# A change to a kernel

A Trainium2 kernel in Tile for eight cores. Each change is traced through the code before it is run; then its result is given, and at the end why.

## The inputs

From the reference program:

~~~python
kernel_name = 'mk_adaln_d1_jaxref_r2_9c056e'
~~~

The reference program's inputs, by name, type and shape, before any split over the cores:

~~~text
L0_attn_x: bfloat16 [8, 1024, 512]
L0_attn_wq: bfloat16 [4, 512, 128]
L0_attn_wk: bfloat16 [4, 512, 128]
L0_attn_wv: bfloat16 [4, 512, 128]
L0_attn_wo: bfloat16 [512, 512]
L0_ffn_W1: bfloat16 [512, 2048]
L0_ffn_b1: bfloat16 [2048]
L0_ffn_W2: bfloat16 [2048, 512]
L0_ffn_b2: bfloat16 [512]
L0_c: bfloat16 [8, 512]
L0_wmod: bfloat16 [512, 3072]
~~~

## The kernel

This version passes the check below. Parts that the changes do not touch are left out, as marked.

~~~python
import numpy as np
import ml_dtypes
from concourse import bass, mybir
from concourse.libnrt import (
    PhysicalAddress,
    get_dma_mask_from_physical,
    logical_to_physical_core_id,
)
AF = mybir.ActivationFunctionType
ALU = mybir.AluOpType
AX = mybir.AxisListType
BF = mybir.dt.bfloat16
F32 = mybir.dt.float32
I32 = mybir.dt.int32
P = 128
T, D, NH, DH, INTER = 1024, 512, 4, 128, 2048
RC_LO, RC_HI = 1e-25, 1e20
NT = T // P
ALL = ("core_a", "core_b", "hbm")
POOL = mybir.EngineType.Pool
PE = mybir.EngineType.PE
ACT = mybir.EngineType.Activation
DVE = mybir.EngineType.DVE
SP = mybir.EngineType.SP
def input_shard_spec():
    return {"L0_attn_x": (ALL, None, None), "L0_c": (ALL, None)}
def _rope_tables():
    half = 32
    dims = np.arange(half, dtype=np.float32)
    freqs = np.power(np.float32(10000.0), -dims / np.float32(half)).astype(np.float32)
    rad = np.arange(T, dtype=np.float32)[None, :] * freqs[:, None]
    tab = np.stack([np.cos(rad), np.sin(rad)], axis=1)
    tab = np.tile(tab, (4, 1, 1))
    return np.ascontiguousarray(tab.astype(ml_dtypes.bfloat16))
def kernel(tc, ins, outs):
    nc = tc.nc
    x_in, c_in = ins["L0_attn_x"], ins["L0_c"]
    out = outs[0]
    tab_dram = nc.inline_tensor(_rope_tables(), name="rope_tab")
    per = tc.sbuf_pool(name="per", bufs=1)
    psum = tc.psum_pool(name="psum", bufs=1)
    with per as per, psum as psum:
        def pt(shape, dt, tag, bufs, name=None):
            return psum.tile(shape, dt, tag=tag, bufs=bufs, name=name or tag)
        def mm_tile():
            return pt([P, 512], F32, "mm", 5)
        x_sb = per.tile([P, NT, D], BF, name="x_sb")
        wo_sb = per.tile([P, NH, D], BF, name="wo_sb")
        w1_sb = per.tile([P, 4, INTER], BF, name="w1_sb")
        w2_sb = per.tile([P, 16, D], BF, name="w2_sb")
        b1_raw = per.tile([P, 16], BF, name="b1_raw")
        b1_sb = per.tile([P, 16], F32, name="b1_sb")
        b2_sb = per.tile([P, D], BF, name="b2_sb")
        ident = per.tile([P, P], BF, name="ident")
        ones = per.tile([P, P], BF, name="ones")
        modc = per.tile([P, 24], F32, name="modc")
        gaB = per.tile([P, D], BF, name="gaB")
        gbB = per.tile([P, D], BF, name="gbB")
        b2g = per.tile([P, D], F32, name="b2g")
        x1 = per.tile([P, NT, D], F32, name="x1")
        oT = per.tile([P, NH, T], BF, name="oT")
        out_sb = per.tile([P, NT, D], BF, name="out_sb")
        early = tc.sbuf_pool(name="early", bufs=1)
        with early as early:
            w_raw = early.tile([P, 2, NH, 4, DH], BF, tag="PT", bufs=2, name="w_raw")
            wk_raw, wq_raw = w_raw[:, 0], w_raw[:, 1]
            wv_raw = early.tile([P, NH, 4, DH], BF, name="wv_raw")
            wmod = [per.tile([P, 4, D], BF, tag="hT", bufs=2, name="wmod0"), early.tile([P, 4, D], BF, tag="PT", bufs=2, name="wmod1")]
            c_sb = early.tile([P, 4], BF, name="c_sb")
            tab = early.tile([P, 2, T], BF, name="tab")
            xv = x_in[0].rearrange("(t p) d -> p t d", p=P)
            wmv = ins["L0_wmod"].rearrange("(p k) n -> p k n", k=4)
            def load_w(raw, nm, eng):
                eng.dma_start(out=raw, in_=ins[nm].rearrange("h (p k) e -> p h k e", k=4))
            nc.sync.dma_start(out=x_sb[:, 0:1, :], in_=xv[:, 0:1, :])
            nc.sync.dma_start(out=c_sb[:], in_=c_in[0].rearrange("(p k) -> p k", k=4))
            nc.sync.dma_start(out=x_sb[:, 1:2, :], in_=xv[:, 1:2, :])
            nc.sync.dma_start(out=x_sb[:, 2:4, :], in_=xv[:, 2:4, :])
            nc.sync.dma_start(out=wmod[0][:], in_=wmv[:, :, 0:D])
            nc.sync.dma_start(out=wmod[1][:], in_=wmv[:, :, D : 2 * D])
            load_w(wv_raw[:], "L0_attn_wv", nc.sync)
            load_w(wk_raw, "L0_attn_wk", nc.sync)
            nc.sync.dma_start(out=tab[:, :, 0:512], in_=tab_dram[:, :, 0:512])
            nc.sync.dma_start(out=x_sb[:, 4:8, :], in_=xv[:, 4:8, :])
            load_w(wq_raw, "L0_attn_wq", nc.sync)
            nc.sync.dma_start(out=tab[:, :, 512:1024], in_=tab_dram[:, :, 512:1024])
            wmod2 = per.tile([P, 4, 4 * D], BF, tag="hT", bufs=2, name="wmod2")
            nc.sync.dma_start(out=wmod2[:], in_=wmv[:, :, 2 * D : 6 * D])
            nc.sync.dma_start(out=wo_sb[:], in_=ins["L0_attn_wo"].rearrange("(h p) n -> p h n", p=P))
            nc.sync.dma_start(out=b1_raw[:], in_=ins["L0_ffn_b1"].rearrange("(p m) -> p m", m=16))
            nc.sync.dma_start(out=b2_sb[:], in_=ins["L0_ffn_b2"][:].unsqueeze(0).broadcast_to([P, D]))
            nc.sync.dma_start(out=w1_sb[:], in_=ins["L0_ffn_W1"].rearrange("(k p) n -> p k n", p=P))
            nc.sync.dma_start(out=w2_sb[:], in_=ins["L0_ffn_W2"].rearrange("(p m) n -> p m n", m=16))
            nc.gpsimd.memset(ones[:], 1.0)
            nc.gpsimd.affine_select(
                out=ident[:], in_=ones[:], pattern=[[1, P]], compare_op=ALU.is_equal,
                fill=0.0, base=0, channel_multiplier=-1,
            )
            warm = per.tile([P, 512], BF, name="warm")
            nc.gpsimd.memset(warm[:], 1.0)
            eps = early.tile([P, 1], F32, name="eps")
            nc.vector.memset(eps[:], 1e-5)
            junk = early.tile([P, 2], F32, name="junk")
            def warm_up(n):
                mp = mm_tile()
                for _ in range(n):
                    nc.tensor.matmul(mp[:], lhsT=warm[:, 0:P], rhs=warm[:], start=True, stop=True)
            sc = early.tile([P, 4], F32, name="sc")
            sc2 = early.tile([P, 4, 2], BF, name="sc2")
            def silu_c():
                nc.gpsimd.tensor_scalar(out=sc[:], in0=sc[:], scalar1=1.0, scalar2=None, op0=ALU.add)
                nc.vector.reciprocal(out=sc[:], in_=sc[:])
                nc.gpsimd.tensor_tensor(out=sc[:], in0=c_sb[:], in1=sc[:], op=ALU.mult)
                nc.gpsimd.tensor_copy(out=sc2[:, :, 0], in_=sc[:])
                nc.gpsimd.tensor_tensor(out=sc2[:, :, 1], in0=sc[:], in1=sc2[:, :, 0], op=ALU.subtract)
            def mod_cols(mp, src, col0, strided, b0, nblk):
                for b in range(b0, b0 + nblk):
                    for k in range(4):
                        if strided:
                            lhsT = src[:, k, b % 4 : b % 4 + 4 * (P - 1) + 1 : 4]
                        else:
                            lhsT = src[:, k, col0 + b * P : col0 + (b + 1) * P]
                        nc.tensor.matmul(
                            mp[:, 2 * b : 2 * b + 2], lhsT=lhsT, rhs=sc2[:, k, :],
                            start=k == 0, stop=k == 3,
                        )
            def mod_reduce(mp, dst0, nblk):
                nc.vector.tensor_reduce(
                    out=modc[:, dst0 : dst0 + nblk],
                    in_=mp[:, 0 : 2 * nblk].rearrange("p (b two) -> p b two", two=2),
                    axis=AX.X, op=ALU.add,
                )
            def newton(var, v, y, a):
                nc.vector.tensor_scalar(out=v, in0=var, scalar1=1e-5, scalar2=None, op0=ALU.add)
                nc.vector.tensor_scalar(
                    out=y.bitcast(I32), in0=v.bitcast(I32), scalar1=1, scalar2=None, op0=ALU.logical_shift_right)
                nc.vector.tensor_scalar(
                    out=y.bitcast(I32), in0=y.bitcast(I32), scalar1=-1.0, scalar2=float(0x5F3759DF),
                    op0=ALU.mult, op1=ALU.add,
                )
                for _ in range(2):
                    nc.vector.scalar_tensor_tensor(out=a, in0=y, scalar=-0.5, in1=v, op0=ALU.mult, op1=ALU.mult)
                    nc.vector.tensor_tensor(out=a, in0=a, in1=y, op=ALU.mult)
                    nc.vector.scalar_tensor_tensor(out=y, in0=a, scalar=1.5, in1=y, op0=ALU.add, op1=ALU.mult)
            def ln_stats(pool, src_fn, n, tag):
                mv = pool.tile([P, n, 2], F32, tag=tag + "mv", bufs=2, name=tag + "mv")
                for i in range(n):
                    st = pool.tile([P, 6], F32, tag=tag + "st", bufs=4, name=tag + "st")
                    nc.vector.bn_stats(out=st[:], in_=src_fn(i))
                    nc.vector.bn_aggr(out=mv[:, i, :], in_=st[:])
                v = pool.tile([P, n], F32, tag=tag + "v", bufs=2, name=tag + "v")
                y = pool.tile([P, n], F32, tag=tag + "y", bufs=2, name=tag + "y")
                a = pool.tile([P, n], F32, tag=tag + "a", bufs=2, name=tag + "a")
                newton(mv[:, :, 1], v[:], y[:], a[:])
                return mv, y
            def ln_apply(dst, src, mv, y, i):
                nc.vector.tensor_scalar(
                    out=dst, in0=src, scalar1=mv[:, i, 0:1], scalar2=y[:, i : i + 1],
                    op0=ALU.subtract, op1=ALU.mult,
                )
            xnT = per.tile([P, 4, T], BF, tag="xh", bufs=1, name="xnT")
            QT = early.tile([P, NH, T], BF, name="QT")
            KT = early.tile([P, NH, T], BF, name="KT")
            V = early.tile([P, NT, NH, DH + 2], BF, name="V")
            nc.gpsimd.memset(V[:, :, :, DH : DH + 1], 1.0)
            xns1 = {}
            mv1 = early.tile([P, NT, 2], F32, name="mv1")
            sd1 = early.tile([P, NT], F32, name="sd1")
            rs1 = early.tile([P, NT], F32, name="rs1")
            nb1 = early.tile([P, NT], F32, name="nb1")
            for g in range(2):
                xns1[g] = [per.tile([P, D], BF, tag="xn2", bufs=4, name="xn") for _ in range(4)]
            st1 = {}
            def ln1_bn(t):
                st1[t] = early.tile([P, 6], F32, tag="l1st", bufs=4, name="l1st")
                nc.vector.bn_stats(out=st1[t][:], in_=x_sb[:, t, :])
            def ln1_ag(t):
                nc.vector.bn_aggr(out=mv1[:, t, :], in_=st1[t][:])
            def ln1_sd(t0, t1):
                nc.scalar.activation(sd1[:, t0:t1], mv1[:, t0:t1, 1], AF.Sqrt, bias=eps[:, 0:1])
            def ln1_rs(t0, t1):
                nc.vector.reciprocal(out=rs1[:, t0:t1], in_=sd1[:, t0:t1])
            def ln1_apply(t, by_act):
                dst = xns1[t // 4][t % 4][:]
                if by_act:
                    nc.scalar.activation(
                        dst, x_sb[:, t, :], AF.Identity, bias=nb1[:, t : t + 1], scale=rs1[:, t : t + 1])
                else:
                    nc.vector.tensor_scalar(
                        out=dst, in0=x_sb[:, t, :], scalar1=mv1[:, t, 0:1], scalar2=rs1[:, t : t + 1],
                        op0=ALU.subtract, op1=ALU.mult,
                    )
            def ln1_tps():
                return [pt([P, 2, 512], BF, "tr", 1), pt([P, 2, 512], BF, "mm", 5)]
            def ln1_transpose(g, tps, order=(0, 1, 2, 3)):
                for i in order:
                    for k in range(4):
                        nc.tensor.transpose(
                            tps[k // 2][:, k % 2, i * P : (i + 1) * P], xns1[g][i][:, k : k + 4 * (P - 1) + 1 : 4],
                            ident[:],
                        )
            def ln1_evac(g, tps, parts=1):
                w = 512 // parts
                for part in range(parts):
                    for kk in range(2):
                        for k2 in range(2):
                            k = kk * 2 + k2
                            c0 = part * w
                            dst = xnT[:, k, g * 512 + c0 : g * 512 + c0 + w]
                            src = tps[kk][:, k2, c0 : c0 + w]
                            if kk == 0:
                                nc.vector.tensor_scalar(
                                    out=dst, in0=src, scalar1=modc[:, 4 + k : 5 + k], scalar2=modc[:, k : k + 1],
                                    op0=ALU.mult, op1=ALU.add,
                                )
                            else:
                                nc.scalar.activation(
                                    dst, src, AF.Identity, bias=modc[:, k : k + 1], scale=modc[:, 4 + k : 5 + k])
            wk_s = early.tile([P, 4, 4, P], BF, name="wk_s")
            wq_s = early.tile([P, 4, 4, P], BF, name="wq_s")
            def reorder(dst, raw, eng):
                for s in range(2):
                    eng.tensor_copy(
                        out=dst[:, :, s, :].rearrange("p k (h e) -> p k h e", h=NH),
                        in_=raw[:, :, :, s * 32 : s * 32 + 32].rearrange("p h k e -> p k h e"),
                    )
                for s in range(2):
                    eng.tensor_copy(
                        out=dst[:, :, 2 + s, :].rearrange("p k (h e) -> p k h e", h=2),
                        in_=raw[:, 2 * s : 2 * s + 2, :, 64:128].rearrange("p h k e -> p k h e"),
                    )
            def rope(dst, eo, g):
                gs = slice(g * 512, (g + 1) * 512)
                e, o = eo
                cs, sn = tab[:, 0, gs], tab[:, 1, gs]
                pr = [early.tile([P, 512], BF, tag="pr%d" % j, bufs=2, name="pr") for j in range(4)]
                nc.vector.tensor_tensor(out=pr[0][:], in0=e[:], in1=cs, op=ALU.mult)
                nc.vector.tensor_tensor(out=pr[1][:], in0=o[:], in1=sn, op=ALU.mult)
                eng = nc.gpsimd if g == 0 else nc.vector
                eng.tensor_tensor(out=pr[2][:], in0=e[:], in1=sn, op=ALU.mult)
                nc.gpsimd.tensor_tensor(out=pr[3][:], in0=o[:], in1=cs, op=ALU.mult)
                for r, (a, b, op) in enumerate(((0, 1, ALU.subtract), (2, 3, ALU.add))):
                    for h in range(NH):
                        hs = slice(32 * h, 32 * h + 32)
                        nc.vector.tensor_tensor(
                            out=dst[32 * r : 32 * r + 32, h, gs], in0=pr[a][hs, :], in1=pr[b][hs, :], op=op)
            def qk_units(dst, w, g):
                gs = slice(g * 512, (g + 1) * 512)
                eo = []
                for s in range(4):
                    mp = mm_tile()
                    for k in range(4):
                        nc.tensor.matmul(mp[:], lhsT=w[:, k, s, :], rhs=xnT[:, k, gs], start=k == 0, stop=k == 3)
                    if s < 2:
                        t = early.tile([P, 512], BF, tag="eo%d" % s, bufs=2, name="eo")
                        nc.scalar.copy(t[:], mp[:])
                        eo.append(t)
                    else:
                        for h2 in range(2):
                            nc.scalar.copy(dst[64:128, 2 * (s - 2) + h2, gs], mp[64 * h2 : 64 * h2 + 64, :])
                    yield
                    if s == 1:
                        rope(dst, eo, g)
            def v_units(g):
                for t in range(4 * g, 4 * g + 4):
                    mp = mm_tile()
                    for k in range(4):
                        nc.tensor.matmul(
                            mp[:].rearrange("p (h e) -> p h e", h=NH), lhsT=xnT[:, k, t * P : (t + 1) * P],
                            rhs=wv_raw[:, :, k, :], start=k == 0, stop=k == 3,
                        )
                    nc.scalar.copy(V[:, t, :, 0:DH], mp[:].rearrange("p (h e) -> p h e", h=NH))
                    yield
            o_tiles = {}
            PTs = {}
            rcs = early.tile([P, 2 * NT * NH // 2], F32, name="rcs")
            okt = early.tile([P, NT * NH], F32, name="okt")
            okm = early.tile([P, 1], F32, name="okm")
            okb = early.tile([P, 1], BF, name="okb")
            flag = early.tile([1, 1], I32, name="flag")
            def safe_flag():
                nc.vector.tensor_scalar(out=okt[:], in0=rcs[:], scalar1=RC_LO, scalar2=None, op0=ALU.is_ge)
                nc.vector.scalar_tensor_tensor(
                    out=okt[:], in0=rcs[:], scalar=RC_HI, in1=okt[:], op0=ALU.is_le, op1=ALU.mult)
                nc.vector.tensor_reduce(out=okm[:], in_=okt[:], axis=AX.X, op=ALU.min)
                nc.vector.tensor_copy(out=okb[:], in_=okm[:])
            def safe_count():
                op = pt([P, 2, DH + 2], F32, "o", 2)
                nc.tensor.matmul(op[0:1, 0, 0:1], lhsT=okb[:], rhs=ones[:, 0:1], start=True, stop=True)
                nc.vector.tensor_scalar(
                    out=flag[:], in0=op[0:1, 0, 0:1], scalar1=P - 0.5, scalar2=None, op0=ALU.is_lt)
            def redo_with_true_max(mp_f21):
                fa = early.tile([P, 2, T], F32, tag="PT", bufs=2, name="fa")
                fb = early.tile([P, 2, T], BF, tag="PT", bufs=2, name="fb")
                sb, rel, pb, pbT = fa[:, 0, :], fa[:, 1, :], fb[:, 0, :], fb[:, 1, :]
                sm = early.tile([P, 12], F32, name="sm")
                row0, mx, rc, y, v, a = (sm[:, i : i + 1] for i in range(6))
                st, mv = sm[:, 6:12], early.tile([P, 2], F32, name="smv")
                o = o_tiles[0][:, 0, :]
                oTt = oT[:, :, 0:P]
                nc.gpsimd.iota(rel, pattern=[[1, T]], base=0, channel_multiplier=-1, allow_small_or_imprecise_dtypes=True)
                nc.vector.memset(row0, 0.0)
                with tc.For_i(0, NT, 1) as t:
                    ts = bass.ds(t * P, P)
                    t1 = bass.ds(t, 1)
                    with tc.For_i(0, NH, 1) as h:
                        h1 = bass.ds(h, 1)
                        nc.vector.tensor_scalar(
                            out=sb, in0=rel, scalar1=row0, scalar2=-1e30 * DH, op0=ALU.is_gt, op1=ALU.mult)
                        for c in range(2):
                            cs = slice(c * 512, (c + 1) * 512)
                            mp = pt([P, 512], F32, "o", 2)
                            nc.tensor.matmul(
                                mp[:].unsqueeze(1), lhsT=QT[:, h1, ts].rearrange("p a q -> p (a q)"), rhs=KT[:, h1, cs],
                                start=True, stop=True)
                            nc.vector.tensor_tensor(out=sb[:, cs], in0=sb[:, cs], in1=mp[:], op=ALU.add)
                        nc.vector.reduce_max(out=mx, in_=sb, axis=AX.X)
                        nc.vector.tensor_scalar(out=mx, in0=mx, scalar1=-1.0 / DH, scalar2=None, op0=ALU.mult)
                        nc.scalar.activation(pb, sb, AF.Exp, scale=1.0 / DH, bias=mx)
                        tp = pt([P, NT, P], BF, "tr", 1)
                        for j in range(NT):
                            nc.tensor.transpose(tp[:, j, :], pb[:, j * P : (j + 1) * P], ident[:])
                        nc.vector.tensor_copy(out=pbT, in_=tp[:].rearrange("p j q -> p (j q)"))
                        op = pt([P, 2, DH + 2], F32, "o", 2)
                        for j in range(NT):
                            nc.tensor.matmul(
                                op[:, 0:1, 0 : DH + 1], lhsT=pbT[:, j * P : (j + 1) * P], rhs=V[:, j, h1, 0 : DH + 1],
                                start=j == 0, stop=j == NT - 1,
                            )
# ... lines 330 to 372 left out
            def attn_s(g, h, after=None):
                PT = early.tile([P, NT, 512], BF, tag="PT", bufs=2, name="PT")
# ... lines 375 to 393 left out
            def attn_pv(g, h):
                PT = PTs[g, h]
# ... lines 396 to 441 left out
            def ln2_norm(g):
                mv, y = ln_stats(per, lambda i: x1[:, g * 4 + i, :], 4, "l2")
                xns2[g] = []
                for i in range(4):
                    xn = per.tile([P, D], BF, tag="xn2", bufs=4, name="xn2")
                    ln_apply(xn[:], x1[:, g * 4 + i, :], mv, y, i)
                    xns2[g].append(xn)
# ... lines 449 to 464 left out
            def ffn1_units(g):
                if g not in hTs:
                    hTs[g] = per.tile([P, 16, 512], BF, tag="hT", bufs=2, name="hT")
# ... lines 468 to 482 left out
            f2_psum = {}
            def ffn2_units(t, c0, c1):
                hT = hTs[t // 4]
                i = t % 4
                mp = mm_tile()
                f2_psum[t] = mp
                for m in range(16):
                    nc.tensor.matmul(
                        mp[:, 0 : c1 - c0], lhsT=hT[:, m, i * P : (i + 1) * P], rhs=w2_sb[:, m, c0:c1],
                        start=m == 0, stop=m == 15,
                    )
                    if m % 4 == 3 and m < 15:
                        yield
                nc.vector.tensor_tensor(
                    out=out_sb[:, t, c0:c1], in0=mp[:, 0 : c1 - c0], in1=x1[:, t, c0:c1], op=ALU.add)
                yield
            def gate_prep(col0, nm):
                g = early.tile([P, 4], F32, tag="gt", bufs=2, name="gt")
                m = early.tile([P, 4], F32, tag="gm", bufs=2, name="gm")
                src = modc[:, col0 : col0 + 4]
                nc.vector.scalar_tensor_tensor(out=m[:], in0=src, scalar=-1.0, in1=src, op0=ALU.mult, op1=ALU.max)
                nc.vector.tensor_scalar(out=m[:], in0=m[:], scalar1=0.25, scalar2=None, op0=ALU.max)
                nc.vector.tensor_scalar(out=g[:], in0=src, scalar1=0.0, scalar2=2.0, op0=ALU.is_ge, op1=ALU.mult)
                nc.vector.scalar_tensor_tensor(out=g[:], in0=g[:], scalar=-1.0, in1=m[:], op0=ALU.add, op1=ALU.mult)
                dg = early.tile([P, 4, P], BF, tag="dg", bufs=2, name="dg")
                for kk in range(4):
                    nc.vector.tensor_scalar(
                        out=dg[:, kk, :], in0=ident[:], scalar1=g[:, kk : kk + 1], scalar2=None, op0=ALU.mult)
                return dg
            def gate_unit(dg, dst):
                mp = mm_tile()
                nc.tensor.matmul(
                    mp[:], lhsT=ones[:], rhs=dg[:].rearrange("p k e -> p (k e)"), start=True, stop=True)
                nc.scalar.copy(dst[:], mp[:])
                yield
            def run(*gens):
                for g in gens:
                    for _ in g:
                        pass
            def chain(*gens):
                for g in gens:
                    yield from g
            def take(gen, n):
                for _ in range(n):
                    next(gen)
                    yield
            def merge(main, fill, ratio, acc=0.0):
                for _ in main:
                    acc += ratio
                    while acc >= 1.0:
                        next(fill, None)
                        acc -= 1.0
            def attn_units(g, after=None, before_last=None):
                prev = None
                for h in range(NH):
                    pv = attn_pv(g, prev) if prev is not None else iter(())
                    for _ in attn_s(g, h, after):
                        next(pv, None)
                        yield
                    for _ in pv:
                        yield
                    prev = h
                if before_last is not None:
                    before_last()
                yield from attn_pv(g, prev)
            def w2_scale(m, eng):
                eng.tensor_tensor(out=w2_sb[:, m, :], in0=w2_sb[:, m, :], in1=gbB[:], op=ALU.mult)
            def add_b2g(t):
                nc.gpsimd.tensor_tensor(out=x1[:, t, :], in0=x1[:, t, :], in1=b2g[:], op=ALU.add)
            h2T = per.tile([P, 4, T], BF, tag="xh", bufs=1, name="h2T")
            o_tiles[0] = early.tile([P, 4, D], BF, name="o0")
            o_tiles[1] = early.tile([P, 4, D], BF, name="o1")
            with tc.manual_schedule(engines={PE, ACT, DVE, POOL}):
                nc.scalar.activation(junk[:, 0:1], eps[:], AF.Exp)
                nc.scalar.activation(sc[:], c_sb[:], AF.Exp, scale=-1.0)
                nc.scalar.activation(junk[:, 1:2], eps[:], AF.Sqrt)
                warm_up(13)
                ln1_bn(0)
                silu_c()
                ln1_bn(1)
                ln1_ag(0)
                ln1_ag(1)
                ln1_bn(2)
                ln1_sd(0, 2)
                ln1_bn(3)
                ln1_rs(0, 2)
                ln1_ag(2)
                nc.vector.scalar_tensor_tensor(
                    out=nb1[:, 0:2], in0=mv1[:, 0:2, 0], scalar=-1.0, in1=rs1[:, 0:2], op0=ALU.mult, op1=ALU.mult)
                ln1_ag(3)
                ln1_sd(2, 4)
                ln1_apply(0, True)
                ln1_apply(1, False)
                ln1_rs(2, 4)
                ln1_apply(2, False)
                ln1_apply(3, False)
                mp = mm_tile()
                tps = ln1_tps()
                mod_cols(mp, wmod[0], 0, True, 0, 4)
                ln1_transpose(0, tps, (1, 0))
                mod_cols(mp, wmod[1], 0, True, 4, 4)
                ln1_transpose(0, tps, (2, 3))
                warm_up(2)
                nc.scalar.activation(junk[:, 0:1], junk[:, 0:1], AF.Exp)
                mod_reduce(mp, 0, 8)
                nc.vector.tensor_scalar(out=modc[:, 4:8], in0=modc[:, 4:8], scalar1=1.0, scalar2=None, op0=ALU.add)
                ln1_evac(0, tps, 2)
                reorder(wk_s, wk_raw, nc.vector)
                run(v_units(0))
                for t in range(4, 8):
                    ln1_bn(t)
                for t in range(4, 8):
                    ln1_ag(t)
            with tc.manual_schedule(engines={PE, POOL}):
                reorder(wq_s, wq_raw, nc.gpsimd)
                newton(mv1[:, 4:8, 1], sd1[:, 4:8], rs1[:, 4:8], nb1[:, 4:8])
                for t in range(4, 8):
                    ln1_apply(t, False)
                run(qk_units(KT, wk_s, 0))
                q0 = qk_units(QT, wq_s, 0)
                next(q0)
                next(q0)
                tps = ln1_tps()
                ln1_transpose(1, tps)
                ln1_evac(1, tps)
                run(q0)
                mp = mm_tile()
                mod_cols(mp, wmod2, 0, False, 0, 16)
                k1 = qk_units(KT, wk_s, 1)
                next(k1)
                next(k1)
                dgs = {}
                def prep():
                    mod_reduce(mp, 8, 16)
                    nc.vector.tensor_scalar(
                        out=modc[:, 16:20], in0=modc[:, 16:20], scalar1=1.0, scalar2=None, op0=ALU.add)
                    dgs["a"] = gate_prep(8, "ga")
                    dgs["b"] = gate_prep(20, "gb")
                    return
                    yield
                def gate_units():
                    yield from gate_unit(dgs["a"], gaB)
                    for h in range(NH):
                        nc.vector.tensor_tensor(out=wo_sb[:, h, :], in0=wo_sb[:, h, :], in1=gaB[:], op=ALU.mult)
                    yield from gate_unit(dgs["b"], gbB)
                    nc.gpsimd.tensor_copy(out=b1_sb[:], in_=b1_raw[:])
                    nc.gpsimd.tensor_tensor(out=b2g[:], in0=b2_sb[:], in1=gbB[:], op=ALU.mult)
                v1 = v_units(1)
                kq1 = chain(k1, prep(), qk_units(QT, wq_s, 1), take(v1, 1), gate_units(), v1)
                merge(attn_units(0, None, lambda: next(kq1)), kq1, 7 / 20, 0.7)
                def after(h):
                    for m in range(2 * h, 2 * h + 2):
                        w2_scale(m, nc.gpsimd)
                a1 = attn_units(1, after)
                for n in (1, 1, 1):
                    for _ in range(n):
                        next(kq1, None)
                    next(a1)
                    if n == 1:
                        next(a1)
                ao = attn_out_units(0)
                next(ao)
                next(kq1, None)
                next(a1)
                run(kq1)
                merge(ao, a1, 1.0)
                ln2_norm(0)
                for _ in range(16):
                    next(a1, None)
                merge(ln2_units(0), a1, 4.0)
                f0 = ffn1_units(0)
# ... lines 654 to 667 left out
                unsafe = nc.values_load(
                    flag[0:1, 0:1], min_val=0, max_val=1,
                    skip_runtime_bounds_check_because="the flag is the result of a comparison, 0 or 1",
                )
                run(f0)
                f20 = ffn2_units(0, 0, D)
                f21 = ffn2_units(1, 0, D)
# ... lines 675 to 680 left out
                next(f21)
                run(l2)
                next(f21)
                for t in range(4, NT):
                    add_b2g(t)
            with tc.If(unsafe != 0, preferred_fallthrough_block=False):
                redo_with_true_max(f2_psum[1])
        late = tc.sbuf_pool(name="late", bufs=1)
        with late as late:
            gath = late.tile([P, NT, 7, D], BF, name="gath")
            chunks = [(t, 0, 512) for t in range(5)] + [(t, c, c + 256) for t in range(5, 8) for c in (0, 256)]
            with tc.collective(
                replica_groups=[list(range(8))], shared_outs=[gath[:]], sems=len(chunks)
            ) as cc:
                ov = out.rearrange("b (t p) d -> p t b d", p=P)
# ... lines 696 to 701 left out
                def send(ci):
                    t, c0, c1 = chunks[ci]
                    for arm in tc.SwitchCoreId([POOL, SP], n=256):
                        lg = arm.logical
                        r = lg % 8
                        if r == 0:
                            nc.sync.dma_start(out=ov[:, t, 0, c0:c1], in_=out_sb[:, t, c0:c1])
                            if ci == 0:
                                cc.wait_entry_barrier(synchronizes=[])
                            cc.wait_inc(cc.sems[ci], n_arr, acquire=[gath[:, t, :, c0:c1]])
                            nc.sync.dma_start(out=ov[:, t, 1:8, c0:c1], in_=gath[:, t, :, c0:c1])
                        else:
# ... lines 714 to 732 left out
~~~

## The check

Each version is built for the chip and then run in the instruction-level simulator with its race detector on. The run must end, and the outputs must be finite and agree with the reference within bounds. A version can fail by a data race, a semaphore race, a deadlock, NaN or inf, wrong values, a read of memory that it has not written, or a refusal by the build. The simulator fills memory that was never written with NaN and refuses most reads of bytes that still belong to an earlier tile. Tile gives a tile its slot at its first write; tiles of one tag take their slots in the order in which the code first writes them, while other ready work may be reordered; a deadlock over slots is found when the kernel is built. The race detector takes semaphore waits and drains, with what follows from them, as order. Queue order serves between TensorE's matmuls and transposes, except in the row-tile case below; on another engine it does not order a compute instruction's write after an earlier compute instruction's read, whatever the distance. It also counts as data races, when nothing orders them, two engines on one PSUM bank and 32-partition quadrant, reads included; two matmuls from different row tiles of one tiling mode into one bank and quadrant; and two Pool instructions in which different Q7 cores both read or both write the same 16 partitions, the cores being counted from each operand's start partition. A wait on an engine's compute instruction covers its earlier compute instructions. Most reads of SBUF or PSUM bytes last written under another tensor's name are refused, padding included.

## Change 1, to the kernel above

~~~diff
--- before.py
+++ after.py
@@ -23,7 +23,7 @@
 DVE = mybir.EngineType.DVE
 SP = mybir.EngineType.SP
 def input_shard_spec():
-    return {"L0_attn_x": (ALL, None, None), "L0_c": (ALL, None)}
+    return {"L0_attn_x": (ALL, None, None), "L0_c": (None, ALL), "L0_wmod": (ALL, None)}
 def _rope_tables():
     half = 32
     dims = np.arange(half, dtype=np.float32)
@@ -65,39 +65,43 @@
             w_raw = early.tile([P, 2, NH, 4, DH], BF, tag="PT", bufs=2, name="w_raw")
             wk_raw, wq_raw = w_raw[:, 0], w_raw[:, 1]
             wv_raw = early.tile([P, NH, 4, DH], BF, name="wv_raw")
-            wmod = [per.tile([P, 4, D], BF, tag="hT", bufs=2, name="wmod0"), early.tile([P, 4, D], BF, tag="PT", bufs=2, name="wmod1")]
-            c_sb = early.tile([P, 4], BF, name="c_sb")
+            R = D // 8
+            wmod = per.tile([R, 6 * D], BF, tag="hT", bufs=2, name="wmod")
+            c_sb = early.tile([R, 8], BF, name="c_sb")
+            part = [early.tile([P, 8, nb], F32, name="part%d" % nb) for nb in (8, 16)]
+            got = [early.tile([P, 8, nb], F32, name="got%d" % nb) for nb in (8, 16)]
             tab = early.tile([P, 2, T], BF, name="tab")
             xv = x_in[0].rearrange("(t p) d -> p t d", p=P)
-            wmv = ins["L0_wmod"].rearrange("(p k) n -> p k n", k=4)
             def load_w(raw, nm, eng):
                 eng.dma_start(out=raw, in_=ins[nm].rearrange("h (p k) e -> p h k e", k=4))
+            mod_ps = pt([P, 512], F32, "o", 2)
+            nc.scalar.dma_start(out=c_sb[:], in_=c_in.rearrange("b p -> p b"))
             nc.sync.dma_start(out=x_sb[:, 0:1, :], in_=xv[:, 0:1, :])
-            nc.sync.dma_start(out=c_sb[:], in_=c_in[0].rearrange("(p k) -> p k", k=4))
+            nc.sync.dma_start(out=wmod[:, 0 : 2 * D], in_=ins["L0_wmod"][:, 0 : 2 * D])
             nc.sync.dma_start(out=x_sb[:, 1:2, :], in_=xv[:, 1:2, :])
             nc.sync.dma_start(out=x_sb[:, 2:4, :], in_=xv[:, 2:4, :])
-            nc.sync.dma_start(out=wmod[0][:], in_=wmv[:, :, 0:D])
-            nc.sync.dma_start(out=wmod[1][:], in_=wmv[:, :, D : 2 * D])
-            load_w(wv_raw[:], "L0_attn_wv", nc.sync)
-            load_w(wk_raw, "L0_attn_wk", nc.sync)
-            nc.sync.dma_start(out=tab[:, :, 0:512], in_=tab_dram[:, :, 0:512])
-            nc.sync.dma_start(out=x_sb[:, 4:8, :], in_=xv[:, 4:8, :])
-            load_w(wq_raw, "L0_attn_wq", nc.sync)
-            nc.sync.dma_start(out=tab[:, :, 512:1024], in_=tab_dram[:, :, 512:1024])
-            wmod2 = per.tile([P, 4, 4 * D], BF, tag="hT", bufs=2, name="wmod2")
-            nc.sync.dma_start(out=wmod2[:], in_=wmv[:, :, 2 * D : 6 * D])
-            nc.sync.dma_start(out=wo_sb[:], in_=ins["L0_attn_wo"].rearrange("(h p) n -> p h n", p=P))
-            nc.sync.dma_start(out=b1_raw[:], in_=ins["L0_ffn_b1"].rearrange("(p m) -> p m", m=16))
-            nc.sync.dma_start(out=b2_sb[:], in_=ins["L0_ffn_b2"][:].unsqueeze(0).broadcast_to([P, D]))
-            nc.sync.dma_start(out=w1_sb[:], in_=ins["L0_ffn_W1"].rearrange("(k p) n -> p k n", p=P))
-            nc.sync.dma_start(out=w2_sb[:], in_=ins["L0_ffn_W2"].rearrange("(p m) n -> p m n", m=16))
+            nc.sync.dma_start(out=wmod[:, 2 * D : 6 * D], in_=ins["L0_wmod"][:, 2 * D : 6 * D])
+            def more_loads():
+                wv = ins["L0_attn_wv"].rearrange("h (p k) e -> p h k e", k=4)
+                nc.sync.dma_start(out=wv_raw[:, 0:2], in_=wv[:, 0:2])
+                nc.sync.dma_start(out=wv_raw[:, 2:4], in_=wv[:, 2:4])
+                load_w(wk_raw, "L0_attn_wk", nc.sync)
+                nc.sync.dma_start(out=tab[:, :, 0:512], in_=tab_dram[:, :, 0:512])
+                nc.sync.dma_start(out=x_sb[:, 4:8, :], in_=xv[:, 4:8, :])
+                load_w(wq_raw, "L0_attn_wq", nc.sync)
+                nc.sync.dma_start(out=tab[:, :, 512:1024], in_=tab_dram[:, :, 512:1024])
+                nc.sync.dma_start(out=wo_sb[:], in_=ins["L0_attn_wo"].rearrange("(h p) n -> p h n", p=P))
+                nc.sync.dma_start(out=b1_raw[:], in_=ins["L0_ffn_b1"].rearrange("(p m) -> p m", m=16))
+                nc.sync.dma_start(out=b2_sb[:], in_=ins["L0_ffn_b2"][:].unsqueeze(0).broadcast_to([P, D]))
+                nc.sync.dma_start(out=w1_sb[:], in_=ins["L0_ffn_W1"].rearrange("(k p) n -> p k n", p=P))
+                nc.sync.dma_start(out=w2_sb[:], in_=ins["L0_ffn_W2"].rearrange("(p m) n -> p m n", m=16))
             nc.gpsimd.memset(ones[:], 1.0)
             nc.gpsimd.affine_select(
                 out=ident[:], in_=ones[:], pattern=[[1, P]], compare_op=ALU.is_equal,
                 fill=0.0, base=0, channel_multiplier=-1,
             )
             warm = per.tile([P, 512], BF, name="warm")
-            nc.gpsimd.memset(warm[:], 1.0)
+            nc.vector.memset(warm[:], 1.0)
             eps = early.tile([P, 1], F32, name="eps")
             nc.vector.memset(eps[:], 1e-5)
             junk = early.tile([P, 2], F32, name="junk")
@@ -105,31 +109,42 @@
                 mp = mm_tile()
                 for _ in range(n):
                     nc.tensor.matmul(mp[:], lhsT=warm[:, 0:P], rhs=warm[:], start=True, stop=True)
-            sc = early.tile([P, 4], F32, name="sc")
-            sc2 = early.tile([P, 4, 2], BF, name="sc2")
+            sc = early.tile([R, 8], F32, name="sc")
+            sc2 = early.tile([R, 8, 2], BF, name="sc2")
             def silu_c():
-                nc.gpsimd.tensor_scalar(out=sc[:], in0=sc[:], scalar1=1.0, scalar2=None, op0=ALU.add)
+                nc.vector.tensor_scalar(out=sc[:], in0=sc[:], scalar1=1.0, scalar2=None, op0=ALU.add)
                 nc.vector.reciprocal(out=sc[:], in_=sc[:])
                 nc.gpsimd.tensor_tensor(out=sc[:], in0=c_sb[:], in1=sc[:], op=ALU.mult)
                 nc.gpsimd.tensor_copy(out=sc2[:, :, 0], in_=sc[:])
                 nc.gpsimd.tensor_tensor(out=sc2[:, :, 1], in0=sc[:], in1=sc2[:, :, 0], op=ALU.subtract)
-            def mod_cols(mp, src, col0, strided, b0, nblk):
+            def mod_cols(b0, nblk):
                 for b in range(b0, b0 + nblk):
-                    for k in range(4):
-                        if strided:
-                            lhsT = src[:, k, b % 4 : b % 4 + 4 * (P - 1) + 1 : 4]
-                        else:
-                            lhsT = src[:, k, col0 + b * P : col0 + (b + 1) * P]
-                        nc.tensor.matmul(
-                            mp[:, 2 * b : 2 * b + 2], lhsT=lhsT, rhs=sc2[:, k, :],
-                            start=k == 0, stop=k == 3,
-                        )
-            def mod_reduce(mp, dst0, nblk):
+                    if b < 8:
+                        c0 = (b // 4) * D + b % 4
+                        lhsT = wmod[:, c0 : c0 + 4 * (P - 1) + 1 : 4]
+                    else:
+                        lhsT = wmod[:, b * P : (b + 1) * P]
+                    nc.tensor.matmul(
+                        mod_ps[:, 16 * b : 16 * b + 16], lhsT=lhsT, rhs=sc2[:].rearrange("p s two -> p (s two)"),
+                        start=True, stop=True,
+                    )
+            def mod_send(cx, i):
+                b0, nblk = (0, 8) if i == 0 else (8, 16)
                 nc.vector.tensor_reduce(
-                    out=modc[:, dst0 : dst0 + nblk],
-                    in_=mp[:, 0 : 2 * nblk].rearrange("p (b two) -> p b two", two=2),
+                    out=part[i][:].rearrange("p s b -> p b s"),
+                    in_=mod_ps[:, 16 * b0 : 16 * (b0 + nblk)].rearrange("p (b s two) -> p b s two", s=8, two=2),
                     axis=AX.X, op=ALU.add,
                 )
+                inc = cx.remote_dma_broadcast_einops(
+                    got[i][:], part[i][:], remote_sem=cx.sems[i], rearrange="R p S b -> S p R b")
+                cx.wait_inc(cx.sems[i], inc, acquire=[got[i][:]])
+            def mod_sum(i):
+                b0, nblk = (0, 8) if i == 0 else (8, 16)
+                nc.vector.tensor_reduce(
+                    out=modc[:, b0 : b0 + nblk], in_=got[i][:].rearrange("p r b -> p b r"), axis=AX.X, op=ALU.add)
+                sc0 = 4 if i == 0 else 16
+                nc.vector.tensor_scalar(
+                    out=modc[:, sc0 : sc0 + 4], in0=modc[:, sc0 : sc0 + 4], scalar1=1.0, scalar2=None, op0=ALU.add)
             def newton(var, v, y, a):
                 nc.vector.tensor_scalar(out=v, in0=var, scalar1=1e-5, scalar2=None, op0=ALU.add)
                 nc.vector.tensor_scalar(
@@ -199,9 +214,9 @@
                             tps[k // 2][:, k % 2, i * P : (i + 1) * P], xns1[g][i][:, k : k + 4 * (P - 1) + 1 : 4],
                             ident[:],
                         )
-            def ln1_evac(g, tps, parts=1):
+            def ln1_evac(g, tps, parts=1, only=None):
                 w = 512 // parts
-                for part in range(parts):
+                for part in range(parts) if only is None else (only,):
                     for kk in range(2):
                         for k2 in range(2):
                             k = kk * 2 + k2
@@ -261,8 +276,20 @@
                     yield
                     if s == 1:
                         rope(dst, eo, g)
-            def v_units(g):
-                for t in range(4 * g, 4 * g + 4):
+            def v_by_halves(t0, n):
+                mps = [mm_tile() for _ in range(n)]
+                for hs in (slice(0, 2), slice(2, 4)):
+                    for i in range(n):
+                        t = t0 + i
+                        for k in range(4):
+                            nc.tensor.matmul(
+                                mps[i][:].rearrange("p (h e) -> p h e", h=NH)[:, hs, :],
+                                lhsT=xnT[:, k, t * P : (t + 1) * P], rhs=wv_raw[:, hs, k, :], start=k == 0, stop=k == 3,
+                            )
+                        if hs.start == 2:
+                            nc.scalar.copy(V[:, t, :, 0:DH], mps[i][:].rearrange("p (h e) -> p h e", h=NH))
+            def v_units(t0, t1):
+                for t in range(t0, t1):
                     mp = mm_tile()
                     for k in range(4):
                         nc.tensor.matmul(
@@ -552,43 +579,52 @@
             h2T = per.tile([P, 4, T], BF, tag="xh", bufs=1, name="h2T")
             o_tiles[0] = early.tile([P, 4, D], BF, name="o0")
             o_tiles[1] = early.tile([P, 4, D], BF, name="o1")
-            with tc.manual_schedule(engines={PE, ACT, DVE, POOL}):
+            with (
+                tc.collective(
+                    replica_groups=[list(range(8))], shared_outs=[got[0][:], got[1][:]], sems=2
+                ) as cx,
+                tc.manual_schedule(engines={PE, ACT, DVE, POOL}),
+            ):
                 nc.scalar.activation(junk[:, 0:1], eps[:], AF.Exp)
                 nc.scalar.activation(sc[:], c_sb[:], AF.Exp, scale=-1.0)
                 nc.scalar.activation(junk[:, 1:2], eps[:], AF.Sqrt)
-                warm_up(13)
+                warm_up(7)
+                silu_c()
                 ln1_bn(0)
-                silu_c()
+                mod_cols(0, 8)
+                nc.scalar.copy(wv_raw[0:1, 0, 0, 0:1], mod_ps[0:1, 0:1])
+                more_loads()
                 ln1_bn(1)
+                mod_send(cx, 0)
                 ln1_ag(0)
                 ln1_ag(1)
-                ln1_bn(2)
                 ln1_sd(0, 2)
-                ln1_bn(3)
                 ln1_rs(0, 2)
-                ln1_ag(2)
                 nc.vector.scalar_tensor_tensor(
                     out=nb1[:, 0:2], in0=mv1[:, 0:2, 0], scalar=-1.0, in1=rs1[:, 0:2], op0=ALU.mult, op1=ALU.mult)
+                ln1_apply(0, True)
+                ln1_apply(1, False)
+                warm_up(3)
+                mod_cols(8, 16)
+                tps = ln1_tps()
+                ln1_transpose(0, tps, (1, 0))
+                ln1_bn(2)
+                mod_sum(0)
+                ln1_evac(0, tps, 2, 0)
+                ln1_bn(3)
+                ln1_ag(2)
                 ln1_ag(3)
                 ln1_sd(2, 4)
-                ln1_apply(0, True)
-                ln1_apply(1, False)
                 ln1_rs(2, 4)
                 ln1_apply(2, False)
                 ln1_apply(3, False)
-                mp = mm_tile()
-                tps = ln1_tps()
-                mod_cols(mp, wmod[0], 0, True, 0, 4)
-                ln1_transpose(0, tps, (1, 0))
-                mod_cols(mp, wmod[1], 0, True, 4, 4)
+                v_by_halves(0, 2)
                 ln1_transpose(0, tps, (2, 3))
-                warm_up(2)
                 nc.scalar.activation(junk[:, 0:1], junk[:, 0:1], AF.Exp)
-                mod_reduce(mp, 0, 8)
-                nc.vector.tensor_scalar(out=modc[:, 4:8], in0=modc[:, 4:8], scalar1=1.0, scalar2=None, op0=ALU.add)
-                ln1_evac(0, tps, 2)
+                ln1_evac(0, tps, 2, 1)
+                mod_send(cx, 1)
                 reorder(wk_s, wk_raw, nc.vector)
-                run(v_units(0))
+                run(v_units(2, 4))
                 for t in range(4, 8):
                     ln1_bn(t)
                 for t in range(4, 8):
@@ -606,16 +642,12 @@
                 ln1_transpose(1, tps)
                 ln1_evac(1, tps)
                 run(q0)
-                mp = mm_tile()
-                mod_cols(mp, wmod2, 0, False, 0, 16)
                 k1 = qk_units(KT, wk_s, 1)
                 next(k1)
                 next(k1)
                 dgs = {}
                 def prep():
-                    mod_reduce(mp, 8, 16)
-                    nc.vector.tensor_scalar(
-                        out=modc[:, 16:20], in0=modc[:, 16:20], scalar1=1.0, scalar2=None, op0=ALU.add)
+                    mod_sum(1)
                     dgs["a"] = gate_prep(8, "ga")
                     dgs["b"] = gate_prep(20, "gb")
                     return
@@ -627,7 +659,7 @@
                     yield from gate_unit(dgs["b"], gbB)
                     nc.gpsimd.tensor_copy(out=b1_sb[:], in_=b1_raw[:])
                     nc.gpsimd.tensor_tensor(out=b2g[:], in0=b2_sb[:], in1=gbB[:], op=ALU.mult)
-                v1 = v_units(1)
+                v1 = v_units(4, 8)
                 kq1 = chain(k1, prep(), qk_units(QT, wq_s, 1), take(v1, 1), gate_units(), v1)
                 merge(attn_units(0, None, lambda: next(kq1)), kq1, 7 / 20, 0.7)
                 def after(h):
~~~

### Trace

1. Hunks in order.
- `input_shard_spec`: `L0_c` becomes sharded on dim 1, and `L0_wmod` is added, sharded on dim 0.
- Loads: one `wmod` [64, 3072] in tag "hT"; `c_sb` [64, 8]; new `part8/16` and `got8/16`; `mod_ps` in PSUM tag "o"; the weight loads move into `more_loads`; the `warm` memset moves to DVE.
- `silu_c`, `mod_cols`, `mod_send` and `mod_sum` are rewritten. `mod_send` uses `cx.sems[0..1]`.
- `ln1_evac` gains `only`; `v_by_halves` is new; `v_units` takes a range.
- First schedule block: wrapped in a collective `cx` and reordered.
- Second block: the old `mod_cols`/`mod_reduce` go, and `mod_sum(1)` comes in.

2. Shapes of the split product. Eight cores hold 512/8 = 64 rows each, so `R = D // 8` = 64 and the local `c` is (8, 64). `c_in.rearrange("b p -> p b")` gives [64, 8]. It is a 512-element strided load on the ACT queue, slow but within the descriptor limit. `wmod` row p and `c_sb` partition p are the same global row. Each matmul contracts K=64: lhsT [64,128], rhs [64,16], out [128,16]. Partial sums over 64 rows, added over 8 cores, give the full 512.

3. Column indices. b=0: c0=0, columns 0,4,..,508. b=5: c0=512+1=513, last column 513+508=1021. b=7: c0=515, last 1023, inside the first DMA's 0:1024. b=8: columns 1024:1152; b=23: 2944:3072. The old code took `wmod2` from column 2D=1024 with `b * P`, the same columns. Output columns end at 16*23+16 = 384, under the 512 fp32 of a bank.

4. Written-bits in `mod_ps`. Every matmul has `start=True, stop=True` and its own 16 columns. A later start clears bits over the bank, not data (the Trainium skill, PSUM page), and nothing accumulates afterwards. The earlier columns survive.

5. Does the exchange land in the right place? `part[i]` is [p, s, b], written through "p s b -> p b s" from "p (b s two) -> p b s two" reduced over `two`: [128, 8, 8] for i=0, [128, 16, 8] for i=1. The pattern "R p S b -> S p R b" sends source R's slice S to core S at `got[:, R, :]`. Core S then holds all eight partial sums for batch S, and `x_in` is sharded by batch. `mod_sum` reduces over r into `modc[:, 0:8]` or `modc[:, 8:24]`, then adds 1 to 4:8 or 16:20, the same columns as before. The hi/lo pair is kept and sums are fp32, so values match.

6. Who writes `got` before it is read? Only the remote DMAs, under that name. `mod_send` follows with `cx.wait_inc(cx.sems[i], inc, acquire=[got[i][:]])`, and `mod_sum(i)` reads afterwards through Tile's dependency. All eight R slices are filled, because every core sends. Each index has its own semaphore, used once, so increments of round 1 cannot meet the wait of round 0. No local tile precedes `got` in its slot: the names `got8` and `got16` differ, as do `part8` and `part16`.

7. Can a core be written before it is ready? `shared_outs=[got[0][:], got[1][:]]` declares the targets to the collective. The explicit `wait_entry_barrier` in `send` stands in the arm r == 0, whose printed lines send no remote data; the other arm is left out. Nothing in `cx` touches the `got` bytes before the remote writes, so an early arrival would have no local write to clash with. No race follows from the printed lines.

8. Cross-core cycle? Of data, send 0 needs `silu_c`, `wmod[:, 0:1024]`, `mod_cols(0, 8)` and the DVE reduction, all local. `mod_sum(0)` waits for every core's send 0. Send 1 comes after it on DVE, needing only round 0 and local work. Every core therefore sends before it waits for that round's data, in both rounds.

9. In-core order of the first block. PE: warm 7, mod 0-7, warm 3, mod 8-23, transposes 1,0, `v_by_halves`, transposes 2,3. ACT: `ln1_apply(0, True)`, evac part 0, `ln1_sd(2, 4)`, V copies, evac part 1. DVE: `mod_sum(0)`, evac part 0, then bn/ag 2-3, `ln1_rs(2, 4)`, applies 2,3. `v_by_halves` needs evac part 0; `ln1_apply(2)` needs `ln1_sd(2, 4)`, which ACT issues before the V copies. No engine waits on something queued behind its own waiter.

10. Does `v_by_halves(0, 2)` read only written data? It reads `xnT` columns 0:256. Evac with parts=2, only=0 has w=256, c0=0, and transposes 1 and 0 filled exactly those columns. The evac reads only `src = tps[kk][:, k2, 0:256]`. Part 1 covers 256:512 after transposes 2,3.

11. Its PSUM groups: for `mps[0]`, heads 0:2 run k=0..3 to completion; `mps[1]` does the same; then heads 2:4 start in the same bank. That start clears bits of a finished group only. The copy is issued at `hs.start == 2`, after both halves, for t=0 and 1. V tiles 2,3 come from `v_units(2, 4)` and 4..7 from `v_units(4, 8)`.

12. `nc.scalar.copy(wv_raw[0:1, 0, 0, 0:1], mod_ps[0:1, 0:1])`: a dummy write of one element. The DMA `wv_raw[:, 0:2]` overwrites it, and Tile orders that write after write. ACT and DVE both read `mod_ps`'s bank; could they collide? Tile serializes two engines on one bank within a tensor, reads included, so the pair is ordered. PE's blocks 8-23 against DVE's first reduction are held the same way.

13. Slots. "o": `mod_ps` occupies one of 2 and is last read in `mod_send(cx, 1)`; later users can wait for that. "mm" in order: warm, warm, tps[1], mps[0], mps[1], then V 2 and 3 in the finished warm slots. "hT": `wmod`, then hT 0, hT 1; the third waits for matmuls long done. "PT": `w_raw`, then the attention tiles, with `wmod1` gone. Banks stay 5+1+2 = 8.

14. SBUF. Visible `per` comes to about 130,112 bytes a partition (hT 32768, w1, w2 and x1 16384 each, and so on). Visible `early` was about 80,976 (PT 16384, QT+KT 16384, V 8320, pr and wk_s+wq_s 8192 each, and so on). Together that is about 211,088 bytes. New: 256+512 twice = 1536, giving about 212,624 against about 212,800. Some 200 bytes remain, with small padding uncertain. Tiles in the left-out lines cannot be counted, so the total cannot be closed; this is the real open risk.

15. Operand legality: the Pool steps in `silu_c` are SBUF only, at start partition 0. The reduction from PSUM has one input and an fp32 output. The `warm` memset on DVE precedes its use by dependency. `part` inside `ln1_evac` is a local name and does not shadow the list used by `mod_send`.

16. Forecast: the exchange, indices, ordering and slots all hold on the printed lines. The riskiest new access is the read of `got` in `mod_sum`, closed by `wait_inc(..., acquire=[got[i][:]])`. The residual doubt is the tight SBUF total. A pass is expected.

Verdict before the run: it passes the check (chance of passing: 72 in 100).

### Result

The version passed the check.

## Why change 1 passed

A near version deadlocked:

~~~text
concourse.bass_interp.DeadlockException: Deadlock detected!
Tile got_126 (needed by I-172, InstRemoteDMABroadcastHostgenTriggerAnt from kernel.py::583) is waiting for a slot of tag 'got' (without tag= or offset=, a tile's tag is its name) of pool 'early' (bufs=1); all of that tag's slots are held by got_125.
If the tiles on a line above must be live at the same time, raise bufs= for their tag or give some of them another tag.
Core 0, ins I-218, InstRemoteDMABroadcastHostgenTriggerAnt from kernel.py::138 deadlocked waiting for instruction I-172, InstRemoteDMABroadcastHostgenTriggerAnt from kernel.py::583 to complete in instruction I-218
[cut]
~~~

From that version to this one:

~~~diff
--- before.py
+++ after.py
@@ -69,6 +69,6 @@
             wmod = per.tile([R, 6 * D], BF, tag="hT", bufs=2, name="wmod")
             c_sb = early.tile([R, 8], BF, name="c_sb")
-            part = [early.tile([P, 8, nb], F32, name="part") for nb in (8, 16)]
-            got = [early.tile([P, 8, nb], F32, name="got") for nb in (8, 16)]
+            part = [early.tile([P, 8, nb], F32, name="part%d" % nb) for nb in (8, 16)]
+            got = [early.tile([P, 8, nb], F32, name="got%d" % nb) for nb in (8, 16)]
             tab = early.tile([P, 2, T], BF, name="tab")
             xv = x_in[0].rearrange("(t p) d -> p t d", p=P)
~~~

The easiest place to break was the pair of receive tiles. `cx` declares both at once with `shared_outs=[got[0][:], got[1][:]]`, so both must hold slots together, and the pool `early` has `bufs=1`.

The rule comes from the message: without `tag=` or `offset=`, a tile's tag is its name. In the near version both tiles were named "got", so one slot served two tiles. The build reported that `got_126` "is waiting for a slot of tag 'got'" while "all of that tag's slots are held by got_125". Here `name="got%d" % nb` gives got8 and got16, two tags with one slot each. `part8` and `part16` are split the same way. `got_125` is likely `got[0]` and `got_126` likely `got[1]`, from the order of the list.

The exchange itself also holds. The rearranging broadcast is a push, and `inc` is announced on `cx.sems[i]`, a separate semaphore per round. `cx.wait_inc(cx.sems[i], inc, acquire=[got[i][:]])` holds no engine by itself, but it makes the later read of `got[i]` in `mod_sum` wait for the count. `mod_sum` follows `mod_send` in both rounds, and each send needs no remote data of its own round.

On a chip. No chip run of this version is shown, and a pass in the simulator leaves that open.

The trace in hindsight. The pass was forecast for sound reasons. Step 6 decided it: "the names `got8` and `got16` differ", which is the line the near version lacked, though the step did not follow one shared name to a deadlock.

Step 8 says "Send 1 comes after it on DVE"; only its reduction is on DVE, and the order holds. Step 14's "about 212,624" covers only visible tiles; left-out lines keep it a partial sum, and the pass settles that the build found space. Step 7 looked at `send`, which belongs to the later collective `cc`; for `cx` it rested on `shared_outs`, and the pass closes it for the simulator only. Step 9 is false in one detail: it puts both bn steps of tiles 2 and 3 after evac part 0, but `ln1_bn(2)` stands before `mod_sum(0)` in the code. That step reads only `x_sb`, so the conclusion on order holds.

To carry over. When a change makes several tiles in one comprehension from a pool with `bufs=1`, and a collective needs them live together, check that each has its own name or tag, or that `bufs=` is raised for their tag.
